# A change to a kernel

A Trainium2 kernel in raw Bass for eight cores. Each change is traced through the code before it is run; then its result is given, and at the end why.

## The inputs

From the reference program:

~~~python
kernel_name = 'mk_recurrent_d2_jaxref_1024_1cded3'
~~~

The reference program's inputs, by name, type and shape, before any split over the cores:

~~~text
L0_attn_x: float32 [8, 2048, 1024]
L0_attn_Wq: float32 [16, 64, 1024]
L0_attn_bq: float32 [16, 64]
L0_attn_Wk: float32 [16, 64, 1024]
L0_attn_bk: float32 [16, 64]
L0_attn_Wv: float32 [16, 64, 1024]
L0_attn_bv: float32 [16, 64]
L0_ffn_w_gate: float32 [2816, 1024]
L0_ffn_w_up: float32 [2816, 1024]
L0_ffn_w_down: float32 [1024, 2816]
L1_attn_norm_w: float32 [1024]
L1_attn_A_w: float32 [1024, 1024]
L1_attn_A_b: float32 [1024]
L1_attn_B_w: float32 [1024, 1024]
L1_attn_C_w: float32 [1024, 1024]
L1_attn_D_w: float32 [1024, 1024]
L1_attn_out_w: float32 [1024, 1024]
L1_attn_out_b: float32 [1024]
L1_ffn_norm_weight: float32 [1024]
L1_ffn_gate_w: float32 [8, 1024]
L1_ffn_w1: float32 [8, 2048, 1024]
L1_ffn_b1: float32 [8, 2048]
L1_ffn_w2: float32 [8, 1024, 2048]
L1_ffn_b2: float32 [8, 1024]
~~~

## The kernel

This version passes the check below. Parts that the changes do not touch are left out, as marked.

~~~python
import numpy as np
import ml_dtypes
import concourse.bass as bass
import concourse.mybir as mybir
from concourse.bass_types import AP
from concourse.bass_utils import run_bass_kernel_spmd
F32 = mybir.dt.float32
BF16 = mybir.dt.bfloat16
I32 = mybir.dt.int32
U16 = mybir.dt.uint16
AF = mybir.ActivationFunctionType
ALU = mybir.AluOpType
AX = mybir.AxisListType
B, S, D = 8, 2048, 1024
NT = S // 128
ND = D // 128
H, HD = 16, 64
NP = H // 2
FFN_I = 2816
MOE_H = 2048
NE = 8
class _NullInst:
    def then_inc(self, *a, **k):
        return self
class _NullEng:
    def __getattr__(self, name):
        def f(*a, **k):
            return _NullInst()
        return f
class Ctr:
    def __init__(self, handle):
        self.h = handle
        self.v = 0
    def bump(self, n=1):
        self.v += n
        return self.v
# ... lines 37 to 39 left out
        self.which = which
# ... lines 41 to 53 left out
        def _(e):
            narrative(Prog("sync", e, sems))
        @block.gpsimd
        def _(e):
            narrative(Prog("gpsimd", e, sems))
        @block.tensor
        def _(e):
            narrative(Prog("tensor", e, sems))
        @block.vector
        def _(e):
            narrative(Prog("vector", e, sems))
        @block.scalar
        def _(e):
            narrative(Prog("scalar", e, sems))
def alloc_sems(nc, names):
    return {n: nc.semaphore(n).__enter__() for n in names}
SEM_NAMES = ["sx0", "sx1", "sw0", "sw1", "sw2", "sw3", "gw0", "gw1", "gw2",
             "gw3", "gpd", "sac", "sb2", "ted", "ved", "sed", "std0", "std1",
             "stx0", "stx1", "pod", "scs", "zfs", "tal"]
SEM_GROUPS = {"rings": 8, "wfs": 3, "xts": 8, "xrs": 3, "b2s": 2, "oss": 2, "gas": 4,
              "fin": 4, "xld": 4, "xtr": 4, "rowl": 3, "qbo": 3, "wqk": 2,
              "wvl": 1, "cst": 2, "sot": 2, "wdt": 1, "sld": 1, "xml": 1, "x1o": 1,
              "nwl": 1, "zst": 1, "tst": 1, "zld": 4, "wfl": 4, "owl": 2, "x2l": 4}
SEM_NAMES += [f"{g}{i}" for g, n in SEM_GROUPS.items() for i in range(n)]
class _NSWrap:
    def __init__(self, nc, pfx):
        self._nc = nc
        self._pfx = pfx
    def alloc_sbuf_tensor(self, name, shape, dtype, **kw):
        return self._nc.alloc_sbuf_tensor(self._pfx + name, shape, dtype, **kw)
    def alloc_sbuf_tensor_at(self, name, shape, dtype, **kw):
        return self._nc.alloc_sbuf_tensor_at(self._pfx + name, shape, dtype, **kw)
    def __getattr__(self, a):
        return getattr(self._nc, a)
def phase_barrier(p):
    ctrs = [getattr(p, n) for n in SEM_NAMES]
    for eng in (p.te, p.ve, p.se, p.gp, p.sy):
        for c in ctrs:
            if c.v > 0:
                eng.wait_ge(c.h, c.v)
def strided_ap(t, offset, dims):
    base = t[:].ap[0]
    return AP(t[:].tensor, t[:].offset + offset, [list(base)] + [list(d) for d in dims])
def done_by(inst, ctr, n=1):
    inst.then_inc(ctr.h, n)
    return (ctr, ctr.bump(n))
def after(eng, *tokens):
    for t in tokens:
        if t is not None:
            eng.wait_ge(t[0].h, t[1])
def make_shared(nc, base):
    at = [(base + 31) // 32 * 32]
    sh = {}
    for name, rows, cols, dtype, size in (
            ("ident", 128, 128, BF16, 2), ("identf", 128, 128, F32, 4),
            ("maskd", 128, 128, BF16, 2), ("ones", 128, 128, BF16, 2),
# ... lines 110 to 113 left out
            ("mv1", 128, 2 * NT, F32, 4), ("rstd1", 128, NT, F32, 4),
            ("c01", 128, NT, F32, 4), ("rq", 128, NT, F32, 4), ("nn", 128, 8, F32, 4),
            ("cf", 128, 8, F32, 4), ("b1s", 128, 128, F32, 4), ("abs", 128, 8, F32, 4),
            ("nwa", 128, 8, F32, 4), ("nw2a", 128, 8, F32, 4),
            ("gwf", 128, ND * NE, F32, 4), ("gws", 128, ND * NE, BF16, 2),
            ("rcs", 128, 2 * NE, F32, 4), ("zcol", 128, 1, F32, 4),
            ("wt1", 128, NT, F32, 4), ("wt2", 128, NT, F32, 4), ("ps1", 128, NT, I32, 4),
            ("ps2", 128, NT, I32, 4), ("cnt", 128, 1, F32, 4), ("flag", 128, 1, I32, 4)):
        sh[name] = nc.alloc_sbuf_tensor_at("s_" + name, [rows, cols], dtype, offset=at[0])
        at[0] += (cols * size + 31) // 32 * 32
    return sh, at[0]
def make_l0(nc, dram, pq, sh, wa, pfx="a_"):
    x_h = dram["x"]
    s_h = dram["s0"]
    x1_h = dram["x1"]
    gu_h = dram["wgu"]
    wd_h = dram["wd_flat"]
    wp_h = dram["wd_pre"]
    wp_ = wp_h.ap()
    wd2 = AP(wp_.tensor, wp_.offset, [[FFN_I, D], [1, FFN_I]])
    KB = 1024
    def place(name, shape, dtype, off):
        return nc.alloc_sbuf_tensor_at(pfx + name, shape, dtype, offset=off)
    ident, identf, maskd, ones = sh["ident"], sh["identf"], sh["maskd"], sh["ones"]
    bqs, bks, rs, bst = sh["bqs"], sh["bks"], sh["rs"], sh["bst"]
    mv, rstd, c0, kon = sh["mv"], sh["rstd"], sh["c0"], sh["kon"]
    bm, rc = sh["bm"], sh["rc"]
    mv1, rstd1, c01, rq, nn, cf = (sh["mv1"], sh["rstd1"], sh["c01"], sh["rq"], sh["nn"],
                                   sh["cf"])
    xa = wa + 88 * KB
    ta = xa + 44 * KB
# ... lines 145 to 170 left out
    xm = place("xm", [128, D], F32, ma + 8 * KB)
    xr = place("xr", [128, D], F32, ma + 12 * KB)
    nw2b = place("nw2b", [128, D], F32, ma + 16 * KB)
    zb = place("zb", [128, D], BF16, ma + 20 * KB)
    tb = place("tb", [128, D], BF16, ma + 22 * KB)
    assert ma + 24 * KB <= ua + 64, (ma + 24 * KB, ua)
    SL = [(s * 512, min(512, FFN_I - s * 512)) for s in range(6)]
    UNITS = [("d", u, 0, 0) for u in range(22)]
# ... lines 179 to 182 left out
    NU = len(UNITS)
    def blocks(ap):
        return ap.rearrange("p (n w) -> p n w", w=16)
    def spread(ap):
        return AP(ap.tensor, ap.offset, [list(ap.ap[0]), list(ap.ap[1]), [0, 16]])
    def pair(t, off, stride, n, w):
        b = t[:]
        return AP(b.tensor, b.offset + off, [list(b.ap[0]), [stride, n], [1, w]])
    def narrative(p, layer1):
        V, A, T, G, Y = p.ve, p.se, p.te, p.gp, p.sy
        given = {}
        nxt = layer1(p, given)
        k_xl, k_xn, k_xT, k_xfree = {}, {}, {}, {}
        def load_x(i):
            after(Y, k_xn.get(i - 4))
            k_xl[i] = done_by(Y.dma_start(out=xt[i % 4][:],
                                          in_=x_h.ap()[i * 128:(i + 1) * 128, :]),
                              p.xld[i % 4], 16)
# ... lines 201 to 205 left out
        def load_wqk(hp, free=None):
            after(G, free)
            k_wqk[hp] = done_by(G.dma_start(
                out=wqk[hp % 2][:], in_=dram["wqk_t"].ap()[hp]), p.wqk[hp % 2], 16)
        def load_wv(g, free=None):
            after(G, free)
            k_wv[g] = done_by(G.dma_start(out=wv[:], in_=dram["wv_t"].ap()[g]),
                              p.wvl0, 16)
# ... lines 214 to 220 left out
        G.memset(kon[:, 2:4], -0.5)
        k_kon = done_by(G.memset(kon[:, 4:5], -1.0), p.pod)
        V.memset(ones[:], 1.0)
        for i in range(2):
# ... lines 225 to 227 left out
        def stats(i):
# ... lines 229 to 236 left out
            k = done_by(G.tensor_tensor(r_, mv[:, 2 * i + 1:2 * i + 2], kon[:, 0:1],
                                        ALU.add), p.pod)
            after(G, k)
            k = done_by(G.tensor_tensor(r_, r_, kon[:, 2:3], ALU.pow), p.pod)
            after(G, k)
            k = done_by(G.tensor_tensor(c_, mv[:, 2 * i:2 * i + 1], r_, ALU.mult), p.pod)
            after(G, k)
            k = done_by(G.tensor_tensor(c_, c_, kon[:, 4:5], ALU.mult), p.pod)
            after(A, k, k_xT.get(i - 4))
            k_xn[i] = done_by(A.activation(xnb[i % 4][:], xt[i % 4][:], AF.Identity,
                                           bias=c_, scale=r_), p.sed)
            after(Y, k_xn[i])
            k_xT[i] = done_by(Y.dma_start_transpose(
                out=xnT[:].rearrange("p (j s) -> p j s", j=ND)[:, :, i * 128:(i + 1) * 128],
                in_=xnb[i % 4][:]), p.xtr[i % 4], 16)
# ... lines 252 to 254 left out
        def load_row(u):
            if u >= NU:
                return
            kind, s, gu, r = UNITS[u]
            if kind == "d":
                src = wd_h.ap()[s * 128:(s + 1) * 128, :]
            elif kind == "x":
                src = x_h.ap()[0:128, :]
            else:
                r0 = gu * FFN_I + s * 512 + r * 128
                src = gu_h.ap()[r0:r0 + 128, :]
            after(Y, k_rfree.get(u - 3))
            k_rl[u] = done_by(Y.dma_start(out=row[u % 3][:], in_=src), p.rowl[u % 3], 16)
        def quant(t, q, nb, k_in, k_qb):
# ... lines 269 to 272 left out
            V.drain()
            yield 1.3
            V.tensor_scalar(b_, b_, 2.0 ** 66 / 6.0, 1e-12 * 2.0 ** 66, ALU.mult, ALU.max)
            V.drain()
            V.reciprocal(r_, b_)
            V.drain()
            yield 0.9
            V.scalar_tensor_tensor(blocks(t), blocks(t), 2.0 ** -60, spread(r_),
                                   ALU.mult, ALU.mult)
            V.drain()
            yield 1.35
            q16 = q.bitcast(U16)
            hi = t.bitcast(U16).rearrange("p (n two) -> p n two", two=2)[:, :, 1]
# ... lines 286 to 289 left out
            V.drain()
            yield 1.2
            k_done = done_by(V.scalar_tensor_tensor(
                blocks(q), blocks(q), 2.0 ** 60, spread(b_), ALU.mult, ALU.mult), p.ved)
            V.drain()
            yield 1.35
            return k_read, k_done
        k_wd = []
# ... lines 298 to 338 left out
        def misc():
            n = nm[0]
            nm[0] += 1
            return 6 + n % 2
# ... lines 343 to 388 left out
        def quarter0(n):
            yield from proj_qk(0, n, 0)
            yield from proj_qk(0, n, 1)
            for i in range(4 * n, 4 * n + 4):
                yield from proj_v(0, i)
# ... lines 394 to 413 left out
        STEPS = [(hp, qt, kc) for hp in range(NP) for qt in range(4)
                 for kc in range(4 * qt + 4)]
        NS = len(STEPS)
        def shape(n):
            hp, qt, kc = STEPS[n]
            c = max(0, kc - 4 * qt) * 128
            return c, 512 - c
# ... lines 421 to 439 left out
        def expo(n):
            c, w = shape(n)
            after(A, k_S[n])
            k_ex[n] = done_by(A.activation(
                pair(ex[n % 3], c, 512, 2, w), pair(pq[2 * (n % 2)], c, 512, 2, w),
                AF.Exp), p.sed)
# ... lines 446 to 458 left out
        def sums_out(u, n):
            after(A, k_av[n], k_tr.get(u - 1))
            A.activation(sT[:, 0:512], pq[4][0:65, :], AF.Identity)
            k_sT[u] = done_by(A.activation(sT[:, 512:1024], pq[5][0:65, :], AF.Identity),
                              p.sed)
# ... lines 464 to 490 left out
        FW = [96 + 64 + 33] + [97] * 5 + [64, 0]
        wt = [0.35 + shape(n)[1] / 512 for n in range(NS)]
        WST = sum(wt[0:40])
# ... lines 494 to 507 left out
        def work(cost):
            spent[1] += cost
            while wleft[0] and spent[0] < spent[1]:
                c = next(wgen, None)
                if c is None:
                    wleft[0] = False
                else:
                    spent[0] += c
# ... lines 516 to 521 left out
        def filler(cost, until=None):
            fcost[1] += cost
            while fleft[0] and (fcost[0] < fcost[1] or (until and not until())):
                c = next(fill, None)
                if c is None:
                    fleft[0] = False
                else:
                    fcost[0] += c
        pend = []
        def step(n, look):
# ... lines 532 to 564 left out
            if pend and pend[0][1] <= n:
                while busy[0] and next(fill, None):
                    pass
                tail(pend.pop(0)[0])
# ... lines 569 to 585 left out
        def load_xr(t):
            if t >= NT:
                return
            r_ = row[(X1 + t) % 3]
            after(Y, k_rfree.get(X1 + t - 3))
            k_xr[t] = done_by(Y.dma_start(out=r_[:], in_=x_h.ap()[t * 128:(t + 1) * 128, :]),
                              p.rowl[(X1 + t) % 3], 16)
        def norm_x(t):
            if t >= NT:
                return
            r_ = row[(X1 + t) % 3]
            after(A, k_xr[t])
            k_xin[t] = done_by(A.activation(r_[:], r_[:], AF.Identity,
                                            bias=c0[:, t:t + 1], scale=rstd[:, t:t + 1]),
                               p.sed)
        k_gu, k_h, k_hT, k_dn, k_g, k_mx, k_x1, k_sl, k_xm = ({} for _ in range(9))
        def quant_x(t):
            n = nq[0]
            nq[0] += 1
            k_rfree[X1 + t], k = yield from quant(row[(X1 + t) % 3][:], qb[n % 3][:], 64,
                                                  k_xin[t], k_qfree.get(n - 3))
            after(Y, k, k_gu.get((t - 2, 5)))
            k_xq[t] = k_qfree[n] = done_by(Y.dma_start_transpose(
                out=xqT[t % 2][:].rearrange("p (j c) -> p j c", j=ND), in_=qb[n % 3][:]),
                p.qbo[n % 3], 16)
            load_xr(t + 3)
        PC = [(0, 1024), (1024, 1024), (2048, 768)]
        def quant_h(t, i):
            n = nq[0]
            nq[0] += 1
            o, w = PC[i]
            k_hq[t, i], k = yield from quant(hh[:, o:o + w], qb[n % 3][:, 0:w], w // 16,
                                             None, k_qfree.get(n - 3))
            after(Y, k, k_dn.get(t - 2))
            k_hT[t, i] = k_qfree[n] = done_by(Y.dma_start_transpose(
                out=hqT[t % 2][:, o:o + w].rearrange("p (j c) -> p j c", c=128),
                in_=qb[n % 3][:, 0:w]), p.qbo[n % 3], 16)
        k_hq = {}
        def gate_up(t, s):
            h0, hw = SL[s]
            b = 2 * ((6 * t + s) % 3)
            prev = (t, s - 3) if s >= 3 else (t - 1, s + 3)
            after(T, k_h.get(prev), k_xq[t])
            if t == 0:
                after(T, *k_ws[s])
                after(T, k_sT[31], k_so[31])
            for gu in range(2):
                o = s * 8192 + gu * ND * hw
                for j in range(ND):
                    inst = T.matmul(pq[b + gu][:, 0:hw], xqT[t % 2][:, j * 128:(j + 1) * 128],
                                    wgu[:, o + j * hw:o + (j + 1) * hw],
                                    start=(j == 0), stop=(j == ND - 1))
            k_gu[t, s] = done_by(inst, p.ted)
            h_ = hh[:, h0:h0 + hw]
            after(A, k_gu[t, s], k_hq.get((t - 1, s // 2)))
            k = done_by(A.activation(h_, pq[b][:, 0:hw], AF.Silu), p.sed)
            after(V, k)
            k_h[t, s] = done_by(V.tensor_tensor(h_, h_, pq[b + 1][:, 0:hw], ALU.mult), p.ved)
            V.drain()
        def down(t, half):
            b = 6 + half
            after(T, k_g.get((t - 1, half)), *(k_hT[t, i] for i in range(3)))
            if t == 0:
                after(T, k_wdT[-1], k_so[31])
            for j in range(22):
                inst = T.matmul(pq[b][:], hqT[t % 2][:, j * 128:(j + 1) * 128],
                                wdT[:, j * D + half * 512:j * D + (half + 1) * 512],
                                start=(j == 0), stop=(j == 21))
            k_dn[t] = done_by(inst, p.ted)
            after(A, k_dn[t], k_x1.get(t - 1), k_xr1.get(t - 1))
            k_g[t, half] = done_by(A.activation(gg[:, half * 512:(half + 1) * 512],
                                                pq[b][:], AF.Silu), p.sed)
        def load_sx(t):
            after(Y, k_mx.get(t - 1))
            if t == 0:
                after(Y, k_st[30], k_st[31], k_gu[0, 0])
                done_by(Y.dma_start(
                    out=nw2b[:], in_=dram["normw2_row"].ap().partition_broadcast(128)),
                    p.nwl0, 16)
            k_sl[t] = done_by(Y.dma_start(out=st[:],
                                          in_=s_h.ap()[t * 128:(t + 1) * 128, :]),
                              p.sld0, 16)
            k_xm[t] = done_by(Y.dma_start(out=xm[:],
                                          in_=x_h.ap()[t * 128:(t + 1) * 128, :]),
                              p.xml0, 16)
        k_cf, k_zs, k_xf, k_ts, k_xr1 = {}, {}, {}, {}, {}
        def mix(t):
            after(V, k_g[t, 0], k_g[t, 1], k_sl[t], k_xm[t])
            V.tensor_tensor(gg[:], gg[:], st[:], ALU.mult)
            V.drain()
            k_mx[t] = done_by(V.tensor_tensor(gg[:], gg[:], xm[:], ALU.add), p.ved)
            V.drain()
            after(Y, k_mx[t])
            k_x1[t] = given["x1", t] = done_by(Y.dma_start(
                out=x1_h.ap()[t * 128:(t + 1) * 128, :], in_=gg[:]), p.x1o0, 16)
            V.bn_stats(bst[:, 0:6], gg[:, 0:512])
            V.bn_stats(bst[:, 6:12], gg[:, 512:1024])
            V.drain()
            k = done_by(V.bn_aggr(mv1[:, 2 * t:2 * t + 2], bst[:, 0:12]), p.ved)
            V.drain()
            mean, var = mv1[:, 2 * t:2 * t + 1], mv1[:, 2 * t + 1:2 * t + 2]
            r_, c_, q_ = rstd1[:, t:t + 1], c01[:, t:t + 1], rq[:, t:t + 1]
            one2 = [list(nn[:].ap[0]), [0, 2]]
            after(G, k, k_kon, k_xr1.get(t - 1))
            k = done_by(G.tensor_tensor(r_, var, kon[:, 0:1], ALU.add), p.pod)
            after(G, k)
            k = done_by(G.tensor_tensor(r_, r_, kon[:, 2:3], ALU.pow), p.pod)
            after(G, k)
            G.tensor_tensor(c_, mean, r_, ALU.mult)
            k = done_by(G.tensor_tensor(nn[:, 4:5], var, r_, ALU.mult), p.pod)
            after(G, k)
            G.tensor_tensor(c_, c_, kon[:, 4:5], ALU.mult)
            k = done_by(G.tensor_tensor(nn[:, 4:5], nn[:, 4:5], r_, ALU.mult), p.pod)
            after(G, k)
            rr = AP(nn[:].tensor, nn[:].offset + 4, one2)
            k = done_by(G.tensor_tensor(nn[:, 0:2], rr, kon[:, 0:2], ALU.add), p.pod)
            after(G, k)
            k = done_by(G.tensor_tensor(nn[:, 2:4], nn[:, 0:2], kon[:, 2:4], ALU.pow), p.pod)
            after(G, k)
            G.tensor_tensor(cf[:, 0:2],
                            AP(r_.tensor, r_.offset, [list(r_.ap[0]), [0, 2]]), nn[:, 2:4], ALU.mult)
            k_cf[t] = done_by(G.tensor_tensor(cf[:, 2:4],
                                              AP(c_.tensor, c_.offset, [list(c_.ap[0]), [0, 2]]),
                                              nn[:, 2:4], ALU.mult), p.pod)
            k = done_by(G.tensor_tensor(q_, nn[:, 0:1], nn[:, 2:3], ALU.mult), p.pod)
            after(G, k)
            given["rq"] = done_by(G.tensor_tensor(q_, q_, nn[:, 3:4], ALU.mult), p.pod)
        def rows(t):
            after(A, k_cf[t], k_zs.get(t - 1))
            k = done_by(A.activation(zb[:], gg[:], AF.Identity, bias=cf[:, 2:3],
                                     scale=cf[:, 0:1]), p.sed)
            after(Y, k)
            k_zs[t] = given["z", t] = done_by(Y.dma_start(
                out=dram["z"].ap()[t * 128:(t + 1) * 128, :], in_=zb[:]), p.zst0, 16)
            after(A, k_xf.get(t - 1))
            k_xr1[t] = done_by(A.activation(xr[:], gg[:], AF.Identity, bias=cf[:, 3:4],
                                            scale=cf[:, 1:2]), p.sed)
            given["rows", t] = k_xr1[t]
        def token_rows(t):
            after(V, k_xr1[t], k_ts.get(t - 1))
            if t == 0:
                after(V, (p.nwl0, 16))
            k_xf[t] = done_by(V.tensor_tensor(tb[:], xr[:], nw2b[:], ALU.mult), p.ved)
            after(Y, k_xf[t])
            k_ts[t] = given["t", t] = done_by(Y.dma_start(
                out=dram["t"].ap()[t * 128:(t + 1) * 128, :], in_=tb[:]), p.tst0, 16)
        def run(gen):
            for _ in gen:
                pass
        def part(gen, cost):
            while cost > 0:
                c = next(gen, None)
                if c is None:
                    return
                cost -= c
        for t in range(1, 4):
            load_xr(t)
        norm_x(1)
        next(nxt)
        for t in range(NT):
            end = t == NT - 1
            gate_up(t, 0)
            if t >= 1:
                run(quant_h(t - 1, 2))
            if t >= 2:
                rows(t - 2)
            gate_up(t, 1)
            given["gu", 1] = k_gu[t, 1]
            if t >= 2:
                token_rows(t - 2)
            if end:
                next(nxt)
            if t + 1 < NT:
                run(quant_x(t + 1))
                norm_x(t + 2)
            gate_up(t, 2)
            given["gu", 2] = k_gu[t, 2]
            if end:
                next(nxt)
            run(quant_h(t, 0))
            gate_up(t, 3)
            given["gu", 3], given["h", 3] = k_gu[t, 3], k_h[t, 3]
            g1 = quant_h(t, 1)
            part(g1, 3.0)
            if t >= 1:
                down(t - 1, 0)
            gate_up(t, 4)
            given["h", 4] = k_h[t, 4]
            run(g1)
            if end:
                next(nxt)
            if t >= 1:
                down(t - 1, 1)
            gate_up(t, 5)
            if t >= 1:
                mix(t - 1)
            load_sx(t)
            if 1 <= t < (SLOTS // 128 + 3) // 4:
                next(nxt)
        run(quant_h(NT - 1, 2))
        rows(NT - 2)
        next(nxt)
        token_rows(NT - 2)
        down(NT - 1, 0)
        down(NT - 1, 1)
        given["dn"] = k_dn[NT - 1]
        given["g"] = k_g[NT - 1, 1]
        mix(NT - 1)
        rows(NT - 1)
        token_rows(NT - 1)
        for _ in nxt:
            pass
    return narrative
def _emit_layernorm(p, xn_out, xtile, stt, eps=1e-5, out2=None):
    p.ve.bn_stats(stt[:, 0:6], xtile[:, 0:512])
    p.ve.bn_stats(stt[:, 6:12], xtile[:, 512:1024])
    p.ve.drain()
# ... lines 803 to 824 left out
def make_l1_attn(nc, dram, pq, pfx="c_"):
# ... lines 826 to 835 left out
    xt = [nc.alloc_sbuf_tensor(f"xt{i}", [128, D], F32) for i in range(2)]
    xn1t = [nc.alloc_sbuf_tensor(f"xn1t{i}", [128, D], F32) for i in range(2)]
    xn2b = [nc.alloc_sbuf_tensor(f"xn2b{i}", [128, D], BF16) for i in range(2)]
    tmp = nc.alloc_sbuf_tensor("tmp", [128, D], F32)
    xn2T = nc.alloc_sbuf_tensor("xn2T", [128, ND * S], BF16)
    hT = nc.alloc_sbuf_tensor("hT", [128, ND * S], BF16)
    wsl = [nc.alloc_sbuf_tensor(f"wsl{i}", [128, 4 * ND * 128], BF16) for i in range(2)]
    owT = nc.alloc_sbuf_tensor("owT", [128, ND * D], BF16)
    ab_sb = nc.alloc_sbuf_tensor("ab_sb", [128, 8], F32)
    nwb = nc.alloc_sbuf_tensor("nwb", [128, D], F32)
    obb = nc.alloc_sbuf_tensor("obb", [128, D], F32)
    nwr = nc.alloc_sbuf_tensor("nwr", [1, D], BF16)
    obr = nc.alloc_sbuf_tensor("obr", [1, D], BF16)
    onesb = nc.alloc_sbuf_tensor("onesb", [1, 128], BF16)
    ident = nc.alloc_sbuf_tensor("ident_s", [128, 128], BF16)
    stats = nc.alloc_sbuf_tensor("stats", [128, 32], F32)
    ga = nc.alloc_sbuf_tensor("ga", [128, S], F32)
    gb_ = nc.alloc_sbuf_tensor("gb_", [128, S], F32)
    gc = nc.alloc_sbuf_tensor("gc", [128, S], F32)
    gd = nc.alloc_sbuf_tensor("gd", [128, S], F32)
    hs_ = nc.alloc_sbuf_tensor("hs_", [128, S], F32)
    zcol = nc.alloc_sbuf_tensor("zcol", [128, 1], F32)
    s1t = [nc.alloc_sbuf_tensor(f"s1t{i}", [128, D], F32) for i in range(2)]
    def narrative(p):
# ... lines 860 to 967 left out
        for nk in range(ND):
# ... lines 969 to 981 left out
            for w in range(4):
                for ch in range(4):
                    bank = pq[(w * 4 + ch) % 2]
                    if not (nk == 0 and w == 0 and ch < 2):
                        p.te.wait_ge(p.sed.h, se_ev[(w * 4 + ch - 2) % 100]
                                     if False else se_gprev2)
                    for j in range(ND):
# ... lines 989 to 1076 left out
def make_l1_ffn(nc, dram, pq, pfx="d_"):
# ... lines 1078 to 1090 left out
    xt = [nc.alloc_sbuf_tensor(f"xt{i}", [128, D], F32) for i in range(2)]
    tmp = nc.alloc_sbuf_tensor("tmp", [128, D], F32)
    tb = [nc.alloc_sbuf_tensor(f"tb{i}", [128, D], BF16) for i in range(2)]
    tT = nc.alloc_sbuf_tensor("tT", [128, ND * S], BF16)
    acc = nc.alloc_sbuf_tensor("acc", [128, NT * D], F32)
    hTh = nc.alloc_sbuf_tensor("hTh", [128, NHC2 * 512], BF16)
    w1e = nc.alloc_sbuf_tensor("w1e", [128, ND * MOE_H], BF16)
    w2e = nc.alloc_sbuf_tensor("w2e", [128, NHC2 * D], BF16)
    gwTs = nc.alloc_sbuf_tensor("gwTs", [128, ND * NE], BF16)
    b1s = nc.alloc_sbuf_tensor("b1s", [128, 128], F32)
    b2r = nc.alloc_sbuf_tensor("b2r", [1, D], BF16)
    b2b = nc.alloc_sbuf_tensor("b2b", [128, D], F32)
    nwb = nc.alloc_sbuf_tensor("nwb", [128, D], F32)
    nwr = nc.alloc_sbuf_tensor("nwr", [1, D], BF16)
    onesb = nc.alloc_sbuf_tensor("onesb", [1, 128], BF16)
    ident = nc.alloc_sbuf_tensor("ident_s", [128, 128], BF16)
    stats = nc.alloc_sbuf_tensor("stats", [128, 32], F32)
    gl = nc.alloc_sbuf_tensor("gl", [128, NT * NE], F32)
    comb = nc.alloc_sbuf_tensor("comb", [128, NT * NE], F32)
    gsc = nc.alloc_sbuf_tensor("gsc", [128, 16], F32)
# ... lines 1111 to 1408 left out
        p.sy.wait_ge(p.gw2.h, p.gw2.v)
        p.sy.wait_ge(p.gw3.h, p.gw3.v)
        p.sy.wait_ge(p.std0.h, p.std0.v)
        p.sy.wait_ge(p.std1.h, p.std1.v)
    return narrative
CAP = 640
NBLK = CAP // 128
SLOTS = NE * CAP
HALF = CAP // 2
K0 = 3
def make_l1(nc, dram, pq, sh, wa, pfx="e_"):
    x_h = dram["x1"]
    z_h = dram["z"]
    t_h = dram["t"]
    w_h = dram["wabcd_t"]
    o_h = dram["out"]
    xs_h = dram["xs"]
    os_h = dram["os"]
    w1_h = dram["w1T"]
    w2_h = dram["w2T"]
    b2_h = dram["b2_row"]
    KB = 1024
    def place(name, shape, dtype, off):
        return nc.alloc_sbuf_tensor_at(pfx + name, shape, dtype, offset=off)
    tri, ones, b1s, abs_ = sh["tri"], sh["ones"], sh["b1s"], sh["abs"]
    nwa, nw2a, gwf, gws = sh["nwa"], sh["nw2a"], sh["gwf"], sh["gws"]
    rcs, zcol, rstd, c0, rq = sh["rcs"], sh["zcol"], sh["rstd1"], sh["c01"], sh["rq"]
    wt1, wt2, ps1, ps2 = sh["wt1"], sh["wt2"], sh["ps1"], sh["ps2"]
    cnt, flag = sh["cnt"], sh["flag"]
    W8 = NT * NE
    zT = place("zT", [128, ND * S], BF16, wa)
    wf = [place(f"wf{i}", [128, D], F32, wa + (32 + 4 * i) * KB) for i in range(4)]
    wb = [place(f"wb{i}", [128, 4 * D], BF16, wa + (48 + 8 * i) * KB) for i in range(2)]
    gt = {}
    for k, n in enumerate("abcd"):
        gt[n] = [place(f"g{n}{i}", [128, 512], F32, wa + (64 + 4 * k + 2 * i) * KB)
                 for i in range(2)]
    hT = place("hT", [128, ND * S], BF16, wa + 80 * KB)
    ring = [place(f"ring{i}", [128, 4096], BF16, wa + (112 + 8 * i) * KB) for i in range(8)]
    tall = place("tall", [128, NT * D], BF16, wa + 144 * KB)
# ... lines 1449 to 1463 left out
    def temp(name, cols, dtype, nbytes):
        t = place(name, [128, cols], dtype, tmp[0])
        tmp[0] += nbytes
        return t
# ... lines 1468 to 1476 left out
    def b3(t, n, w):
        b = t[:]
        return AP(b.tensor, b.offset, [list(b.ap[0]), [1, n], [0, w]])
    def r3(t):
        return t[:].rearrange("p (t e) -> p t e", e=NE)
    def rc3(k):
        b = rcs[:]
        return AP(b.tensor, b.offset + k * NE, [list(b.ap[0]), [0, NT], [1, NE]])
    def two_banks(b):
        x = pq[b]
        return AP(x.tensor, x.offset, [list(x.ap[0]), [512, 2], [1, HALF]])
    def narrative(p, l0):
        V, A, T, G, Y = p.ve, p.se, p.te, p.gp, p.sy
        k_tri = done_by(G.dma_start(out=tri[:], in_=dram["tri"].ap()), p.gpd, 16)
        for t, h in ((b1s, "b1_act"), (abs_, "ab_act"), (nwa, "nw_act"),
                     (nw2a, "nw2_act"), (gwf, "gw_act"), (rcs, "rt_const")):
            k_con = done_by(Y.dma_start(out=t[:], in_=dram[h].ap()), p.sac, 16)
        k_zero = done_by(G.memset(zero[:], 0.0), p.pod)
        V.memset(zcol[:], 0.0)
        yield
        after(V, k_con)
        k_gw = done_by(V.tensor_tensor(
            gws[:].rearrange("p (j e) -> p j e", e=NE),
            gwf[:].rearrange("p (j e) -> p j e", e=NE), b3(nw2a, ND, NE), ALU.mult), p.ved)
        after(A, k_zero)
        xs_rows = xs_h.ap().rearrange("(p r) d -> p r d", p=128)
        zr = zero[:]
        for r in range(0, SLOTS // 128, 4):
            n = min(4, SLOTS // 128 - r)
            k_fill = done_by(A.dma_start(
                out=xs_rows[:, r:r + n, :],
                in_=AP(zr.tensor, zr.offset, [list(zr.ap[0]), [0, n], [1, D]])), p.zfs, 16)
            yield
        k_zT = {}
        for g in range(3):
            after(Y, l0["z", 4 * g + 3], l0["gu", 1])
            k_zT[g] = done_by(Y.dma_start_transpose(
                out=zT[:].rearrange("p (j s) -> p j s", j=ND)[:, :, g * 512:(g + 1) * 512],
                in_=z_h.ap()[g * 512:(g + 1) * 512, :]), p.zld[g], 16)
        yield
        k_wf, k_wm = {}, {}
        k_w, ab_free = {}, {}
        def load_w(nk, free=None):
            for w in range(4):
                after(Y, k_wm.get((nk - 1, w)), free)
                k_wf[nk, w] = done_by(Y.dma_start(out=wf[w][:], in_=w_h.ap()[nk, w]),
                                      p.wfl[w], 16)
        def scale_w(nk, w):
            after(V, k_wf[nk, w])
            if w == 0:
                after(V, ab_free.get(nk - 2))
            k_w[nk] = k_wm[nk, w] = done_by(V.tensor_tensor(
                wb[nk % 2][:, w * D:(w + 1) * D].rearrange("p (j n) -> p j n", j=ND),
                wf[w][:].rearrange("p (j n) -> p j n", j=ND), b3(nwa, ND, 128),
                ALU.mult), p.ved)
        load_w(0, l0["gu", 2])
        yield
        after(V, l0["gu", 3])
        for w in range(4):
            scale_w(0, w)
        yield
        k_bank = {b: l0["h", 3 + b // 2] for b in range(4)}
        k_g = {n: {} for n in "abcd"}
        n_ch = [0]
        k_hT = {}
        carry = {}
        def chunk(nk, ch):
            w_ = wb[nk % 2]
            r = n_ch[0] % 2
            n_ch[0] += 1
            for n, w in (("d", 3), ("b", 1), ("a", 0), ("c", 2)):
                b = "dbac".index(n)
                bank = pq[b]
                after(T, k_bank.get(b), k_w[nk])
                if nk == 0:
                    after(T, k_zT[ch])
                for j in range(ND):
                    inst = T.matmul(bank[:], w_[:, w * D + j * 128:w * D + (j + 1) * 128],
                                    zT[:, j * S + ch * 512:j * S + (ch + 1) * 512],
                                    start=(j == 0), stop=(j == ND - 1))
                k_mm = done_by(inst, p.ted)
                g_ = gt[n][r]
                if n == "b":
                    after(V, k_mm, k_g["d"][r])
                    k_bank[b] = k_g["b"][r] = done_by(V.tensor_tensor(
                        g_[:], bank[:], gt["d"][r][:], ALU.mult), p.ved)
                    V.drain()
                    continue
                if n == "d":
                    after(A, k_mm, k_g["b"].get(r))
                    inst = A.activation(g_[:], bank[:], AF.Sigmoid)
                elif n == "a":
                    after(A, k_mm, k_hT.get(r))
                    inst = A.activation(g_[:], bank[:], AF.Sigmoid, bias=abs_[:, nk:nk + 1])
                else:
                    after(A, k_mm, k_hT.get(r))
                    inst = A.activation(g_[:], bank[:], AF.Sigmoid)
                k_bank[b] = k_g[n][r] = done_by(inst, p.sed)
                if n == "a":
                    after(V, k_g["a"][r])
                    init = zcol[:] if ch == 0 else carry[0]
                    V.tensor_tensor_scan(gt["b"][r][:], gt["a"][r][:], gt["b"][r][:],
                                         init, ALU.mult, ALU.add)
                    carry[0] = gt["b"][r][:, 511:512]
                    V.drain()
                elif n == "c":
                    after(V, k_g["c"][r])
                    k_hT[r] = done_by(V.tensor_tensor(
                        hT[:, nk * S + ch * 512:nk * S + (ch + 1) * 512],
                        gt["c"][r][:], gt["b"][r][:], ALU.mult), p.ved)
            ab_free[nk] = k_mm
        chunk(0, 0)
        load_w(1)
        yield
        for i in range(12, NT):
            after(Y, l0["z", i])
            k_zT[3] = done_by(Y.dma_start_transpose(
                out=zT[:].rearrange("p (j s) -> p j s", j=ND)[:, :, i * 128:(i + 1) * 128],
                in_=z_h.ap()[i * 128:(i + 1) * 128, :]), p.zld3, 16)
        after(Y, l0["t", NT - 1], l0["x1", NT - 1])
        k_tall = done_by(Y.dma_start(
            out=tall[:].rearrange("p (t d) -> p t d", d=D),
            in_=t_h.ap().rearrange("(t p) d -> p t d", p=128)), p.tal, 16)
        piece_tok, piece_free = {}, {}
        piece_next = [0]
        def load_piece():
            k = piece_next[0]
            if k >= 8 * NE:
                return
            piece_next[0] += 1
            e, i = k // 8, k % 8
            if k >= 8:
                after(G, piece_free[k - 8])
            if i < 4:
                d_ = ring[i][:].rearrange("p (j h) -> p j h", j=ND)
                s_ = w1_h.ap()[e].rearrange("(j p) h -> p j h", p=128) \
                    [:, :, i * 512:(i + 1) * 512]
            else:
                q = i - 4
                d_ = ring[i][:].rearrange("p (j d) -> p j d", j=4)
                s_ = w2_h.ap()[e].rearrange("(j p) d -> p j d", p=128) \
                    [:, 4 * q:4 * q + 4, :]
            piece_tok[k] = done_by(G.dma_start(out=d_, in_=s_), p.rings[k % 8], 16)
        after(G, l0["dn"])
        for i in range(4):
            load_piece()
        for ch in range(1, 4):
            chunk(0, ch)
            scale_w(1, ch - 1)
        scale_w(1, 3)
        lgp = pq[6]
        after(T, l0["g"], k_gw)
        for tc in range(NT):
            for j in range(ND):
                inst = T.matmul(lgp[:, tc * NE:(tc + 1) * NE],
                                zT[:, j * S + tc * 128:j * S + (tc + 1) * 128],
                                gws[:, j * NE:(j + 1) * NE],
                                start=(j == 0), stop=(j == ND - 1))
        k_lg = done_by(inst, p.ted)
        def top(src, one, best):
            V.tensor_reduce(best[:], r3(src), axis=AX.X, op=ALU.max)
            V.drain()
            V.tensor_tensor(r3(rk), r3(src), b3(best, NT, NE), ALU.is_equal)
            V.drain()
            V.tensor_tensor(r3(rk), r3(rk), rc3(0), ALU.mult)
            V.drain()
            V.tensor_reduce(mx[:], r3(rk), axis=AX.X, op=ALU.max)
            V.drain()
            V.tensor_tensor(r3(one), rc3(0), b3(mx, NT, NE), ALU.is_equal)
            V.drain()
        load_w(2)
        chunk(1, 0)
        after(V, k_lg, l0["rq"])
        V.tensor_tensor(r3(lg), lgp[:, 0:W8].rearrange("p (t e) -> p t e", e=NE),
                        b3(rq, NT, NE), ALU.mult)
        V.drain()
        top(lg, oh1, m1)
        V.scalar_tensor_tensor(ta[:], oh1[:], -1e30, lg[:], ALU.mult, ALU.add)
        V.drain()
        top(ta, oh2, m2)
        k_m = done_by(V.tensor_tensor(msk[:], oh1[:], oh2[:], ALU.add), p.ved)
        k_d = done_by(V.tensor_tensor(m1[:], m1[:], m2[:], ALU.subtract), p.ved)
# ... lines 1659 to 1693 left out
        for tc in range(NT):
            for ps in (ps1, ps2):
                k_sc = done_by(G.indirect_dma_start(
                    out=xs_h.ap(), out_offset=bass.IndirectOffsetOnAxis(ps[:, tc:tc + 1], 0),
                    in_=tall[:, tc * D:(tc + 1) * D], in_offset=None,
                    bounds_check=last_slot, oob_is_err=False), p.scs, 16)
        for w in range(2):
            scale_w(2, w)
        for ch in range(2, 4):
            chunk(1, ch)
            scale_w(2, ch)
        for nk in range(2, K0):
            load_w(nk + 1)
            for ch in range(4):
                chunk(nk, ch)
                scale_w(nk + 1, ch)
        k_first = k_hT[(n_ch[0] - 1) % 2]
        k_wfree = k_wm[K0, 3]
        k_xT, k_mm1 = {}, {}
        def load_xT(e):
            if e < NE:
                after(Y, k_mm1.get(e - 2), k_sc if e == 0 else None,
                      k_first if e < 2 else None)
                k_xT[e] = done_by(Y.dma_start_transpose(
                    out=xTe[e % 2][:].rearrange("p (j c) -> p j c", j=ND),
                    in_=xs_h.ap()[e * CAP:(e + 1) * CAP, :]), p.xrs[e % 2], 16)
        k_b2, b2_free = {}, {}
        def load_b2(e):
            after(Y, b2_free.get(e - 2), k_first if e < 2 else None)
            k_b2[e] = done_by(Y.dma_start(
                out=b2b[e % 2][:],
                in_=b2_h.ap()[:, e * D:(e + 1) * D].partition_broadcast(128)),
                p.b2s[e % 2], 16)
        load_b2(0)
        load_xT(0)
        after(G, k_sc)
        for i in range(4):
            load_piece()
        k_h, k_mm2, k_o = {}, {}, {}
        ost_n = [0]
        for e in range(NE):
            if e + 1 < NE:
                load_b2(e + 1)
            load_xT(e + 1)
            after(T, k_xT[e])
            for hc in range(16):
                b = (hc % 2) * 2
# ... lines 1741 to 1790 left out
            for q in range(4):
                piece_free[e * 8 + 4 + q] = k_mm
            for q in range(4):
                load_piece()
        k_moe = k_mm
        k_oall = [k_o[ost_n[0] - 2], k_o[ost_n[0] - 1]]
        k_gy, gb_free, k_xg = {}, {}, {}
        def gather_pair(tc):
            r = tc % 2
            after(Y, k_moe if tc == 0 else None)
            k_xg[tc] = done_by(Y.dma_start(
                out=gy[:, tc * D:(tc + 1) * D], in_=x_h.ap()[tc * 128:(tc + 1) * 128, :]),
                p.xts[tc % 8], 16)
            after(G, *(k_oall if tc == 0 else ()))
            after(G, gb_free.get(tc - 2))
            ks = []
            for n, (ps, buf) in enumerate(((ps1, gb0), (ps2, gb1))):
                ks.append(done_by(G.indirect_dma_start(
                    out=buf[r][:], out_offset=None, in_=os_h.ap(),
                    in_offset=bass.IndirectOffsetOnAxis(ps[:, tc:tc + 1], 0),
                    bounds_check=last_slot, oob_is_err=False), p.gas[2 * r + n], 16))
            return ks
        def gate_tile(tc, ks):
            r = tc % 2
            g_ = gy[:, tc * D:(tc + 1) * D]
            after(A, k_xg[tc])
            k = done_by(A.activation(g_, g_, AF.Identity, bias=c0[:, tc:tc + 1],
                                     scale=rstd[:, tc:tc + 1]), p.sed)
            after(V, k, *ks)
            V.scalar_tensor_tensor(g_, gb0[r][:], wt1[:, tc:tc + 1], g_,
                                   ALU.mult, ALU.add)
            V.drain()
            k_gy[tc] = gb_free[tc] = done_by(V.scalar_tensor_tensor(
                g_, gb1[r][:], wt2[:, tc:tc + 1], g_, ALU.mult, ALU.add), p.ved)
        k_pair = {}
        load_w(K0 + 1, k_oall[0])
        after(Y, k_oall[1])
        for tc in range(2):
            k_pair[tc] = gather_pair(tc)
        seen = [0]
        def gate_step():
            seen[0] += 1
            tc = seen[0] - 3
            if 0 <= tc < NT:
                gate_tile(tc, k_pair[tc])
                if tc + 2 < NT:
                    k_pair[tc + 2] = gather_pair(tc + 2)
        k_ow = {}
        def load_ow(i, free):
            after(G, *free)
            k_ow[i] = done_by(G.dma_start(
                out=ow[i][:].rearrange("p (j n) -> p j n", j=4),
                in_=dram["outwT"].ap()[i * 512:(i + 1) * 512, :]
                .rearrange("(j p) n -> p j n", p=128)), p.owl[i], 16)
        for nk in range(K0, ND):
            if K0 < nk < ND - 1:
                load_w(nk + 1)
            for ch in range(4):
                chunk(nk, ch)
                if nk + 1 < ND:
                    scale_w(nk + 1, ch)
                gate_step()
            if nk == ND - 2:
# ... lines 1854 to 1859 left out
        def load_x(tc):
            if tc < NT:
                after(Y, k_ab if tc % 4 >= 2 else None, k_moe, b2_free[NE - 1],
                      k_x2f.get(tc - 4))
                k_x2[tc] = done_by(Y.dma_start(
                    out=xt2[tc % 4][:], in_=x_h.ap()[tc * 128:(tc + 1) * 128, :]),
                    p.x2l[tc % 4], 16)
# ... lines 1867 to 1870 left out
        for tc in range(NT):
# ... lines 1872 to 1882 left out
            g_ = gy[:, tc * D:(tc + 1) * D]
            after(A, k_gy[tc])
            k_s = done_by(A.activation(g_, g_, AF.Silu), p.sed)
            for half in range(2):
# ... lines 1887 to 1910 left out
_EXT_INPUTS = [
# ... lines 1912 to 1922 left out
_INTERNALS = [("s0", [S, D]), ("x1", [S, D]), ("xn1", [S, D]), ("s1", [S, D]),
              ("os", [SLOTS, D])]
_INTERNALS_BF = [("wd_pre", [FFN_I, D]), ("xs", [SLOTS, D]), ("z", [S, D]), ("t", [S, D])]
def build_fused():
    nc = bass.Bass("TRN2", target_bir_lowering=False)
    dram = {}
    for n, sh in _EXT_INPUTS:
        dram[n] = nc.dram_tensor(n, sh, F32, kind="ExternalInput")
    for n, sh in _INTERNALS:
        dram[n] = nc.dram_tensor(n, sh, F32, kind="Internal")
    for n, sh in _INTERNALS_BF:
        dram[n] = nc.dram_tensor(n, sh, BF16, kind="Internal")
    dram["out"] = nc.dram_tensor("out", [S, D], F32, kind="ExternalOutput")
    psum = nc.alloc_psum_tensor("psum", [128, 4096], F32)
    pq = [psum[:, 512 * i:512 * (i + 1)] for i in range(8)]
    sems = alloc_sems(nc, SEM_NAMES)
    base = nc.sbuf_base
    sh, wa = make_shared(nc, base)
    narrA = make_l0(nc, dram, pq, sh, wa)
    narrE = make_l1(nc, dram, pq, sh, wa)
    nc.sbuf_base = base
    narrC = make_l1_attn(nc, dram, pq)
    nc.sbuf_base = base
    narrD = make_l1_ffn(nc, dram, pq)
    def narrative(p):
        narrA(p, narrE)
        with p.eng.If(p.eng.value_load(sh["flag"][0:1, 0:1])):
            phase_barrier(p)
            narrC(p)
            phase_barrier(p)
            narrD(p)
# ... lines 1954 to 2026 left out
def kernel(**inputs):
    shared, x = _prep_inputs(inputs)
    nc = build_fused()
    maps = [dict(shared, x=np.ascontiguousarray(x[b])) for b in range(B)]
    res = run_bass_kernel_spmd(nc, maps, core_ids=list(range(B)))
    return np.stack([r["out"] for r in res.results])
~~~

## The check

Each version is built for the chip and then run in the instruction-level simulator with its race detector on. The run must end, and the outputs must be finite and agree with the reference within bounds. A version can fail by a data race, a semaphore race, a deadlock, NaN or inf, wrong values, a read of memory that it has not written, or a refusal by the build. The simulator fills memory that was never written with NaN and refuses most reads of bytes that still belong to an earlier tile.

## Change 1, to the kernel above

~~~diff
--- before.py
+++ after.py
@@ -121,7 +121,9 @@
             ("ps2", 128, NT, I32, 4), ("cnt", 128, 1, F32, 4), ("flag", 128, 1, I32, 4)):
         sh[name] = nc.alloc_sbuf_tensor_at("s_" + name, [rows, cols], dtype, offset=at[0])
         at[0] += (cols * size + 31) // 32 * 32
-    return sh, at[0]
+    wa = at[0]
+    sh["zT"] = nc.alloc_sbuf_tensor_at("s_zT", [128, ND * S], BF16, offset=wa)
+    return sh, wa
 def make_l0(nc, dram, pq, sh, wa, pfx="a_"):
     x_h = dram["x"]
     s_h = dram["s0"]
@@ -715,17 +717,24 @@
             k = done_by(A.activation(zb[:], gg[:], AF.Identity, bias=cf[:, 2:3],
                                      scale=cf[:, 0:1]), p.sed)
             after(Y, k)
-            k_zs[t] = given["z", t] = done_by(Y.dma_start(
-                out=dram["z"].ap()[t * 128:(t + 1) * 128, :], in_=zb[:]), p.zst0, 16)
+            if t < NT - 3:
+                k_zs[t] = done_by(Y.dma_start(
+                    out=dram["z"].ap()[t * 128:(t + 1) * 128, :], in_=zb[:]), p.zst0, 16)
+            else:
+                after(Y, k_gu[NT - 1, 1])
+                k_zs[t] = done_by(Y.dma_start_transpose(
+                    out=sh["zT"][:].rearrange("p (j s) -> p j s", j=ND)
+                    [:, :, t * 128:(t + 1) * 128], in_=zb[:]), p.zst0, 16)
+            given["z", t] = k_zs[t]
             after(A, k_xf.get(t - 1))
             k_xr1[t] = done_by(A.activation(xr[:], gg[:], AF.Identity, bias=cf[:, 3:4],
                                             scale=cf[:, 1:2]), p.sed)
             given["rows", t] = k_xr1[t]
         def token_rows(t):
-            after(V, k_xr1[t], k_ts.get(t - 1))
+            after(G, k_xr1[t], k_ts.get(t - 1))
             if t == 0:
-                after(V, (p.nwl0, 16))
-            k_xf[t] = done_by(V.tensor_tensor(tb[:], xr[:], nw2b[:], ALU.mult), p.ved)
+                after(G, (p.nwl0, 16))
+            k_xf[t] = done_by(G.tensor_tensor(tb[:], xr[:], nw2b[:], ALU.mult), p.pod)
             after(Y, k_xf[t])
             k_ts[t] = given["t", t] = done_by(Y.dma_start(
                 out=dram["t"].ap()[t * 128:(t + 1) * 128, :], in_=tb[:]), p.tst0, 16)
@@ -745,16 +754,14 @@
         for t in range(NT):
             end = t == NT - 1
             gate_up(t, 0)
+            if t >= 2:
+                mix(t - 2)
             if t >= 1:
-                run(quant_h(t - 1, 2))
-            if t >= 2:
-                rows(t - 2)
+                load_sx(t - 1)
             gate_up(t, 1)
             given["gu", 1] = k_gu[t, 1]
             if t >= 2:
-                token_rows(t - 2)
-            if end:
-                next(nxt)
+                rows(t - 2)
             if t + 1 < NT:
                 run(quant_x(t + 1))
                 norm_x(t + 2)
@@ -762,7 +769,11 @@
             given["gu", 2] = k_gu[t, 2]
             if end:
                 next(nxt)
+            if t >= 2:
+                token_rows(t - 2)
             run(quant_h(t, 0))
+            if end:
+                next(nxt)
             gate_up(t, 3)
             given["gu", 3], given["h", 3] = k_gu[t, 3], k_h[t, 3]
             g1 = quant_h(t, 1)
@@ -777,19 +788,18 @@
             if t >= 1:
                 down(t - 1, 1)
             gate_up(t, 5)
-            if t >= 1:
-                mix(t - 1)
-            load_sx(t)
+            run(quant_h(t, 2))
             if 1 <= t < (SLOTS // 128 + 3) // 4:
                 next(nxt)
-        run(quant_h(NT - 1, 2))
+        mix(NT - 2)
+        load_sx(NT - 1)
+        next(nxt)
         rows(NT - 2)
-        next(nxt)
-        token_rows(NT - 2)
         down(NT - 1, 0)
         down(NT - 1, 1)
         given["dn"] = k_dn[NT - 1]
         given["g"] = k_g[NT - 1, 1]
+        token_rows(NT - 2)
         mix(NT - 1)
         rows(NT - 1)
         token_rows(NT - 1)
@@ -1415,7 +1425,7 @@
 NBLK = CAP // 128
 SLOTS = NE * CAP
 HALF = CAP // 2
-K0 = 3
+K0 = 4
 def make_l1(nc, dram, pq, sh, wa, pfx="e_"):
     x_h = dram["x1"]
     z_h = dram["z"]
@@ -1436,7 +1446,7 @@
     wt1, wt2, ps1, ps2 = sh["wt1"], sh["wt2"], sh["ps1"], sh["ps2"]
     cnt, flag = sh["cnt"], sh["flag"]
     W8 = NT * NE
-    zT = place("zT", [128, ND * S], BF16, wa)
+    zT = sh["zT"]
     wf = [place(f"wf{i}", [128, D], F32, wa + (32 + 4 * i) * KB) for i in range(4)]
     wb = [place(f"wb{i}", [128, 4 * D], BF16, wa + (48 + 8 * i) * KB) for i in range(2)]
     gt = {}
@@ -1507,13 +1517,6 @@
                 out=xs_rows[:, r:r + n, :],
                 in_=AP(zr.tensor, zr.offset, [list(zr.ap[0]), [0, n], [1, D]])), p.zfs, 16)
             yield
-        k_zT = {}
-        for g in range(3):
-            after(Y, l0["z", 4 * g + 3], l0["gu", 1])
-            k_zT[g] = done_by(Y.dma_start_transpose(
-                out=zT[:].rearrange("p (j s) -> p j s", j=ND)[:, :, g * 512:(g + 1) * 512],
-                in_=z_h.ap()[g * 512:(g + 1) * 512, :]), p.zld[g], 16)
-        yield
         k_wf, k_wm = {}, {}
         k_w, ab_free = {}, {}
         def load_w(nk, free=None):
@@ -1529,8 +1532,17 @@
                 wb[nk % 2][:, w * D:(w + 1) * D].rearrange("p (j n) -> p j n", j=ND),
                 wf[w][:].rearrange("p (j n) -> p j n", j=ND), b3(nwa, ND, 128),
                 ALU.mult), p.ved)
+        k_zT = {}
+        def load_z(g):
+            after(Y, l0["z", 4 * g + 3], l0["gu", 1])
+            k_zT[g] = done_by(Y.dma_start_transpose(
+                out=zT[:].rearrange("p (j s) -> p j s", j=ND)[:, :, g * 512:(g + 1) * 512],
+                in_=z_h.ap()[g * 512:(g + 1) * 512, :]), p.zld[g], 16)
         load_w(0, l0["gu", 2])
         yield
+        load_z(0)
+        yield
+        load_z(1)
         after(V, l0["gu", 3])
         for w in range(4):
             scale_w(0, w)
@@ -1549,7 +1561,7 @@
                 bank = pq[b]
                 after(T, k_bank.get(b), k_w[nk])
                 if nk == 0:
-                    after(T, k_zT[ch])
+                    after(T, k_zT[ch], k_z12 if ch == 3 else None)
                 for j in range(ND):
                     inst = T.matmul(bank[:], w_[:, w * D + j * 128:w * D + (j + 1) * 128],
                                     zT[:, j * S + ch * 512:j * S + (ch + 1) * 512],
@@ -1585,14 +1597,15 @@
                         hT[:, nk * S + ch * 512:nk * S + (ch + 1) * 512],
                         gt["c"][r][:], gt["b"][r][:], ALU.mult), p.ved)
             ab_free[nk] = k_mm
+        load_z(2)
+        after(Y, l0["z", 12])
+        k_z12 = done_by(Y.dma_start_transpose(
+            out=zT[:].rearrange("p (j s) -> p j s", j=ND)[:, :, 1536:1664],
+            in_=z_h.ap()[1536:1664, :]), p.zld3, 16)
         chunk(0, 0)
         load_w(1)
         yield
-        for i in range(12, NT):
-            after(Y, l0["z", i])
-            k_zT[3] = done_by(Y.dma_start_transpose(
-                out=zT[:].rearrange("p (j s) -> p j s", j=ND)[:, :, i * 128:(i + 1) * 128],
-                in_=z_h.ap()[i * 128:(i + 1) * 128, :]), p.zld3, 16)
+        k_zT[3] = l0["z", NT - 1]
         after(Y, l0["t", NT - 1], l0["x1", NT - 1])
         k_tall = done_by(Y.dma_start(
             out=tall[:].rearrange("p (t d) -> p t d", d=D),
@@ -1617,7 +1630,7 @@
                 s_ = w2_h.ap()[e].rearrange("(j p) d -> p j d", p=128) \
                     [:, 4 * q:4 * q + 4, :]
             piece_tok[k] = done_by(G.dma_start(out=d_, in_=s_), p.rings[k % 8], 16)
-        after(G, l0["dn"])
+        after(G, l0["dn"], k_zT[3])
         for i in range(4):
             load_piece()
         for ch in range(1, 4):
@@ -1646,7 +1659,7 @@
             V.drain()
         load_w(2)
         chunk(1, 0)
-        after(V, k_lg, l0["rq"])
+        after(V, k_lg, l0["rq"], l0["t", NT - 1])
         V.tensor_tensor(r3(lg), lgp[:, 0:W8].rearrange("p (t e) -> p t e", e=NE),
                         b3(rq, NT, NE), ALU.mult)
         V.drain()
@@ -1726,7 +1739,7 @@
                 p.b2s[e % 2], 16)
         load_b2(0)
         load_xT(0)
-        after(G, k_sc)
+        after(G, k_sc, k_xT[0])
         for i in range(4):
             load_piece()
         k_h, k_mm2, k_o = {}, {}, {}
@@ -1797,7 +1810,7 @@
         k_gy, gb_free, k_xg = {}, {}, {}
         def gather_pair(tc):
             r = tc % 2
-            after(Y, k_moe if tc == 0 else None)
+            after(Y, k_moe if tc == 0 else k_gy.get(tc - 8))
             k_xg[tc] = done_by(Y.dma_start(
                 out=gy[:, tc * D:(tc + 1) * D], in_=x_h.ap()[tc * 128:(tc + 1) * 128, :]),
                 p.xts[tc % 8], 16)
~~~

### Trace

1. The diff in order.
 - make_shared: `sh["zT"]` bf16 [128, 16384], 32 KiB, at `wa`.
 - rows: t = 13..15 transpose `zb` straight into zT on `zst0`; earlier t still store to DRAM `z`.
 - token_rows: the multiply moves V to G, token `ved` to `pod`.
 - Main loop: mix(t-2), load_sx(t-1), rows(t-2), token_rows(t-2), quant_h(t,2) and the `next(nxt)` calls move.
 - Tail: mix(14), load_sx(15), `next`, rows(14), down(15), token_rows(14).
 - `K0` 3 to 4.
 - make_l1: the three zT transposes become load_z(0..2), tile 12 uses `zld3`, and k_zT[3] is `l0["z", 15]`.
 - Extra waits: G on k_zT[3], V on t15, G on k_xT[0], Y on k_gy(tc-8) for `xts`.

2. What lies under zT in layer 0? `xa = wa + 88 * KB`, and gate_up reads wgu at `o = s * 8192`, up to 45056 bf16 elements, or 88 KiB. This size fits wgu at wa, although its place line is left out. zT would then cover slices 0 and 1, whose last reader is gate_up(15,1). The direct transposes do `after(Y, k_gu[NT - 1, 1])` and load_z waits `l0["gu", 1]`. rows(13) is traced after gate_up(15,1), so the key exists. Closed.

3. Generator trips. SLOTS = 5120, so the fill loop yields 10 times. The first next reaches the yield after zcol, the one after norm_x(1) does the first fill, and t = 1..9 give nine fills. At t = 15, the next after gate_up(15,2) does load_w(0), the one after quant_h(15,0) does load_z(0), and the one after g1 does load_z(1) and scale_w(0,·). The tail next does load_z(2), tile 12, chunk(0,0) and load_w(1). The final loop does the rest. Every given key then belongs to t = 15: gu1 and gu2 before load_w and load_z, gu3 before scale_w. z3, z7, z11 and z12 have all been traced. Four end steps before, four after.

4. Does `zst0` stay unambiguous? A rewrites zb only after k_zs(t-1), and the DMA follows that activation, so one DMA is in flight at a time. Value 16·16 = 256 for t = 15 therefore covers tiles 13 and 14. The Trainium skill says only the full increment means a DMA has landed; `done_by(..., 16)` uses full counts.

5. Are all zT columns written before a read? load_z(0..2) fill 0..1535, tile 12 fills 1536..1663, and rows(13..15) fill 1664..2047. chunk(0,3) waits k_zT[3] and k_z12, and the logits follow on T. k_z12 is assigned before chunk(0,0) is called. The transpose view matches the form used for xnT: 128 columns in each of eight blocks. All transposes printed here are issued from Y, one stream, so the corruption the Trainium skill describes for two transposing streams is not met.

6. mix and gg. At t = 2: mix(0) reads gg from down(0), traced at t = 1, plus st and xm from load_sx(0) at t = 1. load_sx(1) waits k_mx[0]. rows(0) follows, then down(1,0), whose A write waits k_x1[0] and k_xr1[0], both present. Middle, t = 8: mix(6), load_sx(7), rows(6), down(7), same order. Last: t = 15 has mix(13) and rows(13), then down(14); the tail has mix(14), rows(14), down(15), mix(15), rows(15). The bn_stats reads precede k_cf, hence k_xr1. No overwrite is left open.

7. quant_h(t,2) now closes iteration t. It follows gate_up(t,5), whose product V writes and drains. down(t) in t+1 waits k_hT[t,0..2], and gate_up(t+1,4) waits k_hq[t,2]. The Y side waits k_dn.get(t-2), made in t-1. qb slots still wait k_qfree(n-3), so each `qbo` semaphore has one DMA in flight.

8. token_rows on G: xr, nw2b and tb are SBUF, so no PSUM operand bars the engine. G waits k_xr1[t], k_ts[t-1] and, at t = 0, `nwl0` at 16. rows(t+1) on A waits k_xf[t] before rewriting xr; every such key exists when asked, since token_rows(14) precedes rows(15). Later V writes no longer follow the multiply by program order. The new V wait on t15 before `lg` covers reads of xr, nw2b and tb, because that DMA follows the G op. Closed.

9. Deadlock? G waits z15 after its own mix(15) and token_rows(15); z15 needs A and Y work traced earlier. G then waits k_xT[0]; Y reaches it after load_w(3), load_w(4) and load_b2(0), which need V and T chunks but no piece 4..7. There is no cycle.

10. K0 = 4: chunks 2 and 3 run before the experts, and load_w(4) and scale_w(4,·) are complete. After the experts load_w(5) is issued, nk = 4 scales 5, nk = 5 loads 6, nk = 6 loads 7. Weights are consistent.

11. gate_step: with nk = 4..7 it runs 16 times, so tc = seen-3 ends at 13; with K0 = 3 it ran 20 times and passed 15. Are tiles 14 and 15 gated? The final loop needs k_gy[14] and k_gy[15]. Lines 1854 to 1859, 1867 to 1870 and 1872 to 1882 are left out and may hold remaining calls; a missing call would stop the build with a missing key. Not decidable from the print.

12. The buffer kept during the experts is now wb[0], not wb[1], and hT block 3 (92 to 96 KiB) is now live. The places of xTe, b2b and the output staging are in left-out lines, so a collision can neither be shown nor excluded. The wait k_first follows K0.

13. `xts`: the reload for tc >= 8 now waits k_gy[tc-8], which follows A's wait on the earlier load, so the reused semaphore is ordered. k_gy(tc-8) exists, since gather_pair(tc) is called after gate_tile(tc-2).

14. No printed line yields a fault. The riskiest printed access is the direct transpose into live weight space, closed by `after(Y, k_gu[NT - 1, 1])`. The doubt left is K0 against unseen placement and trailing gate steps; a refusal or a clobbered buffer would come from there. The forecast is a pass with moderate confidence.

Verdict before the run: it passes the check (chance of passing: 66 in 100).

### Result

The version passed the check. It also gave the right result on a Trainium2 chip.

## Why change 1 passed

A near version failed with a semaphore race:

~~~text
SemaphoreRace: SP (I-1222) increments semaphore 140:xts5 from 16 to 32 and is not ordered after Activation (I-36573)'s wait for it >= 16, which can be met by SP (I-1206) (incremented it to 16) and also by this update: on hardware the wait may pass after either.
~~~

From that version to this one:

~~~diff
--- before.py
+++ after.py
@@ -1811,5 +1811,5 @@
         def gather_pair(tc):
             r = tc % 2
-            after(Y, k_moe if tc == 0 else None)
+            after(Y, k_moe if tc == 0 else k_gy.get(tc - 8))
             k_xg[tc] = done_by(Y.dma_start(
                 out=gy[:, tc * D:(tc + 1) * D], in_=x_h.ap()[tc * 128:(tc + 1) * 128, :]),
~~~

The easiest place to break is the reuse of the eight `xts` semaphores in `gather_pair`, and the line that keeps it right is `after(Y, k_moe if tc == 0 else k_gy.get(tc - 8))`.

The load of tile 13 raises `xts5` from 16 to 32, while `gate_tile(5)` makes Activation wait for 16 there. That increment must be ordered after that wait, or after the increment that the wait counted; the message reports that it is not ordered after the wait. `k_gy[5]` comes from Vector after `k`, which Activation signals after its `xts5` wait.

The near version had `None` there. With the old `K0 = 3` the ordering came through `load_w`: loads 12 to 15 followed `load_w(7)` at nk = 6, whose wait on `k_wm[6, 3]` stands behind `gate_tile(8)` in Vector's order.

`K0 = 4` moves every gate step one block later. Loads 12 to 15 fall in nk = 7, where `K0 < nk < ND - 1` issues no `load_w`. The last one, in nk = 6, waits on `k_wm[6, 3]`, behind only `gate_tile(4)`. So `xts4` is still covered and `xts5` is the first that is not, the semaphore the message names. Tile 13 against tile 5 is likely the pair, since the message gives only instruction ids.

The trace in hindsight. The forecast was right. Step 13 decided it: it ties the reload to `k_gy[tc-8]` and that token to Activation's earlier wait. It did not say why the wait became necessary, namely that `K0 = 4` took the `load_w` ordering away, and step 14 named the direct transpose as the riskiest access instead.



Steps 11 and 12 stopped at left-out lines: the gating of tiles 14 and 15, and the placement of expert buffers beside `wb[0]` and hT block 3. The pass settles both for this build. Step 2 took the place of wgu from its 88 KiB size, with the place line left out.

To carry over. When a constant such as `K0` shifts a loop that reuses semaphores, check which wait ordered each reuse before and whether the last iterations still issue it; here the final block has no `load_w`.
